# A change to a kernel

A Trainium2 kernel in raw Bass. Each change is traced through the code before it is run; then its result is given, and at the end why.

## The inputs

From the reference program:

~~~python
kernel_name = 'mk_xattn_ffn_d4_seqx_r8_d6fe4b'
~~~

The reference program's inputs, by name, type and shape:

~~~text
x: float32 [16, 56, 128]
ctx_1024: float32 [16, 1500, 128]
mask_BxS2_bk0: bool [16, 1500]
L0_xattn_Wq: float32 [128, 128]
L0_ffn_Wg: float32 [128, 8]
L0_ffn_bg: float32 [8]
L0_ffn_W1: float32 [8, 128, 512]
L0_ffn_b1: float32 [8, 512]
L0_ffn_W2: float32 [8, 512, 128]
L0_ffn_b2: float32 [8, 128]
L1_xattn_Wq1: float32 [128, 128]
L1_xattn_Wk1: float32 [128, 128]
L1_xattn_Wv1: float32 [128, 128]
L1_xattn_Wq2: float32 [128, 128]
L1_xattn_Wk2: float32 [128, 128]
L1_xattn_Wv2: float32 [128, 128]
L1_xattn_fc1_w: float32 [128, 128]
L1_xattn_fc1_b: float32 [128]
L1_xattn_fc2_w: float32 [128, 128]
L1_xattn_fc2_b: float32 [128]
L1_xattn_ln1_g: float32 [128]
L1_xattn_ln1_b: float32 [128]
L1_xattn_ln2_g: float32 [128]
L1_xattn_ln2_b: float32 [128]
L1_xattn_ln3_g: float32 [128]
L1_xattn_ln3_b: float32 [128]
L1_ffn_w_gate: float32 [384, 128]
L1_ffn_w_up: float32 [384, 128]
L1_ffn_w_down: float32 [128, 384]
L2_xattn_Wq: float32 [128, 1024]
L2_xattn_bq: float32 [1024]
L2_xattn_Wv: float32 [128, 1024]
L2_xattn_bv: float32 [1024]
L2_xattn_Wfc: float32 [1152, 128]
L2_xattn_bfc: float32 [128]
L2_xattn_gamma: float32 [128]
L2_xattn_beta: float32 [128]
L2_ffn_Win: float32 [128, 64]
L2_ffn_bin_: float32 [64]
L2_ffn_W1: float32 [64, 16]
L2_ffn_b1: float32 [64, 16]
L2_ffn_W2: float32 [64, 16]
L2_ffn_b2: float32 [64]
L2_ffn_Wout: float32 [64, 128]
L2_ffn_bout: float32 [128]
L3_xattn_W_Q: float32 [128, 128]
L3_xattn_b_Q: float32 [128]
L3_xattn_W_K: float32 [128, 128]
L3_xattn_b_K: float32 [128]
L3_xattn_W_V: float32 [128, 128]
L3_xattn_b_V: float32 [128]
L3_xattn_W_O: float32 [128, 128]
L3_xattn_b_O: float32 [128]
L3_ffn_router_w: float32 [128, 8]
L3_ffn_w1: float32 [8, 128, 512]
L3_ffn_b1: float32 [8, 512]
L3_ffn_w2: float32 [8, 512, 128]
L3_ffn_b2: float32 [8, 128]
L3_ffn_gamma: float32 [8, 128]
L3_ffn_beta: float32 [8, 128]
~~~

## The kernel

This version passes the check below. Parts that the changes do not touch are left out, as marked.

~~~python
from contextlib import ExitStack
import numpy as np
import concourse.bass as bass
from concourse import mybir
F32 = mybir.dt.float32
F32R = mybir.dt.float32r
I32 = mybir.dt.int32
U8 = mybir.dt.uint8
ALU = mybir.AluOpType
ACT = mybir.ActivationFunctionType
X_AXIS = mybir.AxisListType.X
XY_AXES = mybir.AxisListType.XY
BATCH, TOK, D = 16, 56, 128
PAIRS = BATCH // 2
HALF = 64
KEYS = 1500
CHUNK = 125
CHUNKS = KEYS // CHUNK
EVEN = CHUNK // 16 * 16
BANKS = 3
# ... lines 21 to 29 left out
QBLOCK = 32
# ... lines 31 to 33 left out
HALF_TOK = BATCH // 2 * TOK
SETS = 4
# ... lines 36 to 72 left out
class Stack:
# ... lines 74 to 76 left out
    def sem(self, ctx, name):
        sem = ctx.enter_context(self.nc.semaphore(f"{self.stage}_{name}"))
# ... lines 79 to 94 left out
    def sb(self, ctx, name, shape, dt=F32):
        return ctx.enter_context(self.nc.sbuf_tensor(f"{self.stage}_{name}", shape, dt))
# ... lines 97 to 105 left out
    chain(v.scalar_tensor_tensor(out=out, in0=tt, scalar=2.25, in1=out, op0=ALU.add, op1=ALU.mult))
    chain(v.tensor_tensor(y2, out, out, ALU.mult))
    chain(v.tensor_tensor(tt, y2, far, ALU.mult))
    chain(v.scalar_tensor_tensor(out=y2, in0=tt, scalar=5.0 / 3.0, in1=tt, op0=ALU.add, op1=ALU.mult))
    chain(v.scalar_tensor_tensor(out=out, in0=y2, scalar=1.25, in1=out, op0=ALU.add, op1=ALU.mult))
def layer_norm(v, chain, dst, src, w, eps, ready=None):
# ... lines 112 to 128 left out
class Kernel(Stack):
# ... lines 130 to 132 left out
    def setup(self):
        nc, t = self.nc, self.t
        self.stage = "init"
        with ExitStack() as ctx:
            zeroed, marked, x_in, step = (self.sem(ctx, n) for n in ("zeroed", "marked", "x_in", "step"))
            X, ident, blockm, valid, pick, rowmask, kidx, e_idx, ones = (
# ... lines 139 to 180 left out
    def local_attention(self, stage, self_keys, load_ahead=None):
        nc, t = self.nc, self.t
        self.stage = stage
        X, XN, ident, blockm, PS = self.X, self.XN, self.ident, self.blockm, self.PS
        scale = 1.0 / np.sqrt(8.0) if self_keys else 1.0 / np.sqrt(float(D))
        with ExitStack() as ctx:
# ... lines 187 to 190 left out
            S = self.sb(ctx, "S", [128, PAIRS, 128])
# ... lines 192 to 273 left out
            def _(act):
                act.wait_ge(fold_ps, 1)
                act.copy(fold[:, :], PS[:, 7, 0:128]).then_inc(fold_in, 1)
                for k in range(2):
                    act.wait_ge(xt_ps, k + 1)
                    act.copy(flat(XT)[:, 512 * k:512 * k + 512], PS[:, k, :]).then_inc(xt_in, 1)
# ... lines 280 to 284 left out
                for k in range(2):
                    act.wait_ge(pt_ps, k + 1)
                    act.copy(flat(PT)[:, 512 * k:512 * k + 512], PS[:, k, :]).then_inc(pt_in, 1)
                for k in range(2):
                    act.wait_ge(o_ps, k + 1)
                    act.copy(flat(OT)[:, 512 * k:512 * k + 512], PS[:, 2 + k, :]).then_inc(o_in, 1)
            @block.vector
            def _(v):
# ... lines 293 to 299 left out
                if self_keys:
# ... lines 301 to 303 left out
                    v.tensor_reduce(red[:, 3, :], S[:, :, :], X_AXIS, ALU.add).then_inc(cnt_in, 1)
# ... lines 305 to 320 left out
                v.tensor_tensor(S[:, :, :], S[:, :, :], red[:, 0, :].unsqueeze(2).to_broadcast([128, PAIRS, 128]),
                                ALU.subtract).then_inc(s_ready, 1)
# ... lines 323 to 340 left out
    def moe(self, stage, final, ahead=(), home=None):
        nc, t = self.nc, self.t
        self.stage = stage
        X, XN, ident, PS = self.X, self.XN, self.ident, self.PS
        W1, W2 = (t["L3_ffn_w1"], t["L3_ffn_w2"]) if final else (t["L0_ffn_W1"], t["L0_ffn_W2"])
        B1 = t["b1T3"] if final else t["b1T0"]
        with ExitStack() as ctx:
# ... lines 348 to 360 left out
            add = self.sb(ctx, "add", [EXPERTS, D])
# ... lines 362 to 479 left out
            def _(act):
                for k in range(2):
                    act.wait_ge(xt_ps, k + 1)
                    act.copy(flat(XT)[:, 512 * k:512 * k + 512], PS[:, k, :]).then_inc(xt_in, 1)
                for k in range(2):
                    act.copy(flat(XTh)[:, 512 * k:512 * k + 512], PS[:, k, :]).then_inc(xth_in, 1)
# ... lines 486 to 536 left out
            def _(v):
                chain = Chain(v, step)
                layer_norm(v, chain, XN, X, ln, 1e-5, xn_ready)
                for k in range(2):
                    v.wait_ge(xth_in, k + 1)
                    v.tensor_tensor(flat(XTl)[:, 512 * k:512 * k + 512], PS[:, k, :],
                                    flat(XTh)[:, 512 * k:512 * k + 512], ALU.subtract).then_inc(xtl_in, 1)
# ... lines 544 to 600 left out
    def gates(self, v, chain, logits, lg, red, G, l_ready, p_ready, final, bias):
        shape = [128, PAIRS, EXPERTS]
        wide = lambda r: r.unsqueeze(2).to_broadcast(shape)
# ... lines 604 to 609 left out
        v.tensor_tensor(less, L, wide(red[:, 0, :]), ALU.subtract).then_inc(l_ready, 1)
# ... lines 611 to 627 left out
    def layer_one(self, l2):
        t = self.t
        self.stage = "l1"
        with ExitStack() as whole:
# ... lines 632 to 639 left out
            def load_ahead(sp):
# ... lines 641 to 643 left out
                sp.dma_start(col[:, :], t["L1_xattn_fc1_b"].unsqueeze(1)).then_inc(w_in, 16)
# ... lines 645 to 657 left out
    def cross_attention(self, w, col, row, gb, w_in, W, WQ, ffn_in, l2):
        nc, t = self.nc, self.t
        self.stage = "l1c"
        X, XN, ident, PS = self.X, self.XN, self.ident, self.PS
        scale = 1.0 / float(np.sqrt(8.0))
        with ExitStack() as ctx:
# ... lines 664 to 668 left out
            P = l2.P
# ... lines 670 to 674 left out
            COUNT, LENGTH, TOP, BIAS, SUM, INV = range(6)
# ... lines 676 to 780 left out
            def _(act):
                act.wait_ge(fold_ps, 1)
                act.copy(fold[:, :], PS[:, 7, 0:128]).then_inc(fold_in, 1)
                for k in range(2):
                    act.wait_ge(xt_ps, k + 1)
                    act.copy(flat(XT)[:, 512 * k:512 * k + 512], PS[:, k, :]).then_inc(xt_in, 1)
                for k in range(2):
                    act.wait_ge(qt_ps, k + 1)
                    act.copy(flat(QT)[:, 512 * k:512 * k + 512], PS[:, 2 + k, :]).then_inc(qt_in, 1)
                def one(n, u, known):
# ... lines 791 to 797 left out
                    if live(known, 0, PAIRS):
# ... lines 799 to 801 left out
                        act.activation(P[u][:, :], P[u][:, :], ACT.Exp, bias=small[:, BIAS, u:u + 1],
                                       scale=scale, accum_out=small[:, SUM, u:u + 1]).then_inc(p_in, 1)
                for n in range(PAIRS + 1):
                    one(n, n % 2, n)
                for k in range(2):
                    act.wait_ge(ot_ps, k + 1)
                    act.copy(flat(QT)[:, 512 * k:512 * k + 512], PS[:, k, :]).then_inc(ot_in, 1)
                for k in range(2):
                    act.wait_ge(xt_ps, k + 3)
                    act.copy(flat(XT)[:, 512 * k:512 * k + 512], PS[:, 4 + k, :]).then_inc(xt_in, 1)
# ... lines 812 to 816 left out
            def _(v):
# ... lines 818 to 822 left out
                def one(n, u, known):
                    if live(known, 0, PAIRS):
# ... lines 825 to 830 left out
                        v.tensor_scalar(Pv, E, 0.0, None, ALU.not_equal, ALU.add,
                                        accum_out=small[:, COUNT, u:u + 1]).then_inc(cnt_in, 1)
# ... lines 833 to 870 left out
    def dequantised_weights(self, v, chain, W, WQ, wmax):
        wb = W[:, :].rearrange("p (n k) -> p n k", k=QBLOCK)
        wq = WQ[:, :].rearrange("p (n k) -> p n k", k=QBLOCK)
        wide = lambda r: r.unsqueeze(2).to_broadcast([128, 3 * FFN1 // QBLOCK, QBLOCK])
# ... lines 875 to 890 left out
        b.cT, b.c = self.sb(ctx, "cT", [128, KEYS]), self.sb(ctx, "c", [CHUNK, CHUNKS * D])
        b.both = both = self.sb(ctx, "cTs", [128, 2 * KEYS + 2 * HEADS * D], F32R)
# ... lines 893 to 898 left out
    def head_weights(self, ctx, b):
# ... lines 900 to 904 left out
        two, part = 2 * KEYS, CHUNKS * D
# ... lines 906 to 914 left out
    def load_head_weights(self, sp, b):
# ... lines 916 to 922 left out
        sp.dma_start(b.bo[:, :], t["L2_xattn_bfc"].unsqueeze(1)).then_inc(b.w_in, 16)
    def load_features(self, sp, b, n):
        s = n % SLOTS
        for par in range(2):
            sp.dma_start(b.feats[s][par], self.t["ctxT"][2 * n + par]).then_inc(b.feat_in[s], 16)
# ... lines 928 to 934 left out
    def load_context(self, sp, b, n):
        one = bass.ds(n, 1)
        sp.dma_start(b.cT[:, :], self.t["ctxT"][one].rearrange("a d k -> d (a k)")).then_inc(b.raw_in, 16)
        sp.dma_start(b.c[:, :].rearrange("k (c d) -> k c d", d=D), self.t["ctx_1024"][one].rearrange(
            "a (c k) d -> k (a c) d", k=CHUNK)).then_inc(b.raw_in, 16)
    def quantised_ffn(self, WQ, l2):
        nc, t = self.nc, self.t
        self.stage = "l1q"
        X, XN, ident, PS = self.X, self.XN, self.ident, self.PS
        with ExitStack() as ctx:
# ... lines 945 to 962 left out
            part = lambda a, b: a[:, b // 2, b % 2, :]
# ... lines 964 to 1044 left out
            def _(act):
# ... lines 1046 to 1052 left out
                for g in range(4):
                    act.wait_ge(b_ps, 2 * (g // 2) + 2)
                    act.copy(four(l2.BHh, g), bank(3 + g))
                    act.copy(four(BHf[:, :], g), bank(3 + g)).then_inc(b_in, 1)
                def joined(g, n):
                    act.wait_ge(b_ps, 4 + 2 * (g // 2) + 2)
                    act.copy(four(l2.CH[:, :, :].rearrange("p h d -> p (h d)"), g), bank(n)).then_inc(b_in, 1)
                for dst, ps, done in ((Gt, g_ps, g_in), (U, u_ps, u_in)):
                    for i, b in enumerate(ORDER):
                        act.wait_ge(ps, i + 1)
                        act.copy(part(dst, b), PS[:, b, 0:HALF_TOK]).then_inc(done, 1)
# ... lines 1064 to 1073 left out
                act.copy(bvT[:, :], PS[:, 6, 8:16]).then_inc(bias_in, 1)
                for j in range(GCHUNKS):
                    act.wait_ge(u1_in, j + 1)
                    act.activation(chunk(U, j), chunk(U, j), ACT.Identity, bias=minus[:, 0:1]).then_inc(u2_in, 1)
                act.wait_ge(o1_in, 1)
                act.activation(half(U, 0), half(U, 0), ACT.Identity, bias=minus[:, 0:1]).then_inc(o_ready, 1)
            @block.vector
            def _(v):
# ... lines 1082 to 1097 left out
                def low_products(g):
                    v.wait_ge(b_in, 2 * (g // 2) + 2)
                    v.tensor_tensor(l2.BHl[:, 512 * g:512 * g + 512], BHf[:, 512 * g:512 * g + 512],
                                    l2.BHh[:, 512 * g:512 * g + 512], ALU.subtract).then_inc(bl_in, 1)
# ... lines 1102 to 1126 left out
                def top_of(n, m):
                    v.tensor_reduce(red[:, n:n + 1], most[:, n, 0:m], X_AXIS, ALU.max).then_inc(top_in, 1)
# ... lines 1129 to 1190 left out
    def unit_ffn(self):
        nc, t = self.nc, self.t
        self.stage = "l2f"
        X, XN, ident, PS = self.X, self.XN, self.ident, self.PS
        JJ = INNER // 2
        with ExitStack() as ctx:
# ... lines 1197 to 1206 left out
            S = self.sb(ctx, "S", [128, PAIRS * 128])
# ... lines 1208 to 1216 left out
            def _(sp):
                for par in range(2):
                    rows = slice(M2 * par, M2 * par + M2)
                    sp.dma_start(win[:, par, :], t["L2_ffn_Win"]).then_inc(w_in, 16)
                    sp.dma_start(bin_[rows, :], t["L2_ffn_bin_"].unsqueeze(1)).then_inc(w_in, 16)
# ... lines 1222 to 1224 left out
                sp.dma_start(b2[:, :], t["L2_ffn_b2"].unsqueeze(1)).then_inc(w_in, 16)
                sp.dma_start(bout[:, :], t["L2_ffn_bout"].unsqueeze(1)).then_inc(w_in, 16)
# ... lines 1227 to 1254 left out
            def _(act):
                for k in range(2):
                    act.wait_ge(xt_ps, k + 1)
                    act.copy(XT[:, 512 * k:512 * k + 512], PS[:, k, :]).then_inc(xt_in, 1)
# ... lines 1259 to 1297 left out
    def project_heads(self, b, heads):
        nc, t = self.nc, self.t
        self.stage = "l2fold"
        X, XN, ident, PS = self.X, self.XN, self.ident, self.PS
        scale = 1.0 / float(np.sqrt(64.0))
        with ExitStack() as ctx:
            XTh, XTl = (self.sb(ctx, n, [128, PAIRS, 128], F32R) for n in ("XTh", "XTl"))
            ln = self.norm_scratch(ctx)
            xn_ready, xt_ps, xt_in, xtl_in, q_ps, q_in, ql_in, step = (self.sem(ctx, n) for n in (
# ... lines 1307 to 1310 left out
            def _(pe):
# ... lines 1312 to 1316 left out
                for n in range(2 * HEADS):
# ... lines 1318 to 1326 left out
                    pe.matmul(q, b.BHl[:, D * h:D * h + D], high, start=False, stop=True).then_inc(q_ps, 1)
            def queries(n):
                dst = heads(n % 2)[:, :, n // 2, :]
                src = PS[:, 4 + n % 4, 0:HALF_TOK].rearrange("p (b q) -> p b q", q=TOK)
                return dst, src
            @block.scalar
            def _(act):
                act.wait_ge(b.raw_in, 32)
                act.copy(b.cTh[:, 0, :], b.cT[:, :]).then_inc(b.high_in, 1)
                act.copy(b.cc[:, 0, :, 0, :], b.c[:, :].rearrange("k (c d) -> k c d", d=D)).then_inc(b.high_in, 1)
                for k in range(2):
                    act.wait_ge(xt_ps, k + 1)
                    act.copy(flat(XTh)[:, 512 * k:512 * k + 512], PS[:, 2 + k, :]).then_inc(xt_in, 1)
                    act.copy(flat(b.XT)[:, 512 * k:512 * k + 512], PS[:, 2 + k, :]).then_inc(xt_in, 1)
                for n in range(0, 2 * HEADS, 2):
                    act.wait_ge(q_ps, n + 1)
# ... lines 1343 to 1346 left out
            def _(g):
# ... lines 1348 to 1354 left out
                for k in range(2):
                    some = slice(k * (CHUNKS // 2), (k + 1) * (CHUNKS // 2))
# ... lines 1357 to 1359 left out
            def _(v):
                chain = Chain(v, step)
                layer_norm(v, chain, XN, X, ln, 1e-5, xn_ready)
                for k in range(2):
                    v.wait_ge(xt_in, 2 * k + 2)
                    v.tensor_tensor(flat(XTl)[:, 512 * k:512 * k + 512], PS[:, 2 + k, :],
                                    flat(XTh)[:, 512 * k:512 * k + 512], ALU.subtract).then_inc(xtl_in, 1)
                for n in range(1, 2 * HEADS, 2):
                    v.wait_ge(q_ps, n + 1)
# ... lines 1369 to 1371 left out
    def attend(self, b):
        nc, t = self.nc, self.t
        self.stage = "l2att"
        QP, QH, QL, cT, c, cTh, cTl, cc, P = b.QP, b.QH, b.QL, b.cT, b.c, b.cTh, b.cTl, b.cc, b.P
        raw_in, high_in, split = b.raw_in, b.high_in, b.split
        load_context = lambda sp, n: self.load_context(sp, b, n)
        ident, PS = self.ident, self.PS
        with ExitStack() as ctx:
# ... lines 1380 to 1414 left out
            def _(g):
                chain = Chain(g, split_step)
                def low_part(slot, k):
                    half = slice(k % 2 * (KEYS // 2), (k % 2 + 1) * (KEYS // 2))
                    some = slice(k % 2 * (CHUNKS // 2), (k % 2 + 1) * (CHUNKS // 2))
# ... lines 1420 to 1426 left out
                def split_query(n, m):
# ... lines 1428 to 1432 left out
                    g.tensor_tensor(QL[m % 2][:, :], QP[:, at], QH[m % 2][:, :], ALU.subtract).then_inc(q_in, 1)
# ... lines 1434 to 1448 left out
                batch_pair(BATCH // 2 - 1, True)
            @block.tensor
            def _(pe):
                def one(n, u, known):
                    s, s1 = u % 2, (u + 1) % 2
                    if live(known, 0, TILES):
# ... lines 1455 to 1457 left out
                        for g in range(BANKS):
# ... lines 1459 to 1466 left out
                    if live(known, 1, TILES):
                        pe.wait_ge(pn_in, n)
                        for g in range(BANKS):
                            for j in range(4):
                                at = CHUNK * (4 * g + j)
                                mm = pe.transpose(PS[0:CHUNK, 3 * s1 + g, 128 * j:128 * j + 128],
                                                  P[s1][:, at:at + CHUNK], ident[:, :])
# ... lines 1474 to 1512 left out
            def _(act):
                def high_part(slot, k):
                    if k == 0:
                        act.copy(cTh[:, slot, :], cT[:, :]).then_inc(high_in, 1)
                    else:
                        act.copy(cc[:, slot, :, 0, :], c[:, :].rearrange("k (c d) -> k c d", d=D)
                                 ).then_inc(high_in, 1)
                def one(n, u, known):
                    s, s1 = u % 2, (u + 1) % 2
                    if live(known, 1, TILES):
# ... lines 1523 to 1525 left out
                        for g in range(BANKS):
                            act.wait_ge(pt_ps, 3 * n - 2 + g)
                            act.copy(PT[:, 4 * g:4 * g + 4, PLACE[u1], 0, :],
                                     PS[0:CHUNK, 3 * s1 + g, :].rearrange("k (c r) -> k c r", r=128)
                                     ).then_inc(hi_in, 1)
                    if live(known, 0, TILES):
# ... lines 1532 to 1535 left out
                        Pv = P[s][:, :].rearrange("p (b k) -> p b k", b=BANKS)
                        act.activation(Pv, PS[:, 3 * s:3 * s + 3, 0:BANK_KEYS], ACT.Exp,
                                       bias=neg[:, s:s + 1], accum_out=total[:, s:s + 1]).then_inc(p_in, 1)
                    back, size, chunks = piece(u)
                    if size == 2 and chunks[0] > 0 and live(known, back, TILES):
                        a = (u - back) % UNROLL
                        act.wait_ge(o_ps, n - back + 2)
                        if PLACE[a] < PLACE[a + 1]:
                            act.copy(QP[:, bass.ds((n - back) * 128, 256)], PS[:, bank(a), 0:256]
                                     ).then_inc(pair_in, 2)
                        else:
                            for j in range(2):
                                act.copy(QP[:, bass.ds((n - back + j) * 128, 128)],
# ... lines 1549 to 1557 left out
            def _(v):
                def one(n, u, known):
# ... lines 1560 to 1565 left out
                    if live(known, 1, TILES):
                        at = PLACE[(u - 1) % UNROLL]
                        for g in range(BANKS):
                            v.wait_ge(hi_in, 3 * n - 2 + g)
                            v.tensor_tensor(PT[:, 4 * g:4 * g + 4, at, 1, :],
                                            PS[0:CHUNK, 3 * s1 + g, :].rearrange("k (c r) -> k c r", r=128),
                                            PT[:, 4 * g:4 * g + 4, at, 0, :], ALU.subtract
# ... lines 1573 to 1589 left out
    def combine(self, b, heads, tokens):
# ... lines 1591 to 1593 left out
        X, XN, ident, PS = self.X, self.XN, self.ident, self.PS
        with ExitStack() as ctx:
            ZT = self.sb(ctx, "ZT", [128, BATCH, HALF])
# ... lines 1597 to 1603 left out
            def _(sp):
                for k, name in enumerate(("gamma", "beta")):
                    sp.dma_start(gb[:, k, :], t["L2_xattn_" + name].partition_broadcast(128)).then_inc(gb_in, 16)
            @block.tensor
            def _(pe):
                for g in range(2):
                    z = PS[:, g, 0:HALF_TOK]
# ... lines 1611 to 1615 left out
                for g in range(2):
                    pe.wait_ge(zt_in, g + 1)
                    for j in range(4):
                        mm = pe.transpose(PS[:, 2 + g, 128 * j:128 * j + 128],
                                          ZT[:, 8 * g + 2 * j:8 * g + 2 * j + 2, :].rearrange("p a q -> p (a q)"),
                                          ident[:, :])
                    mm.then_inc(z_ps, 1)
            @block.scalar
            def _(act):
                act.wait_ge(zeroed, 1)
                for g in range(2):
                    act.wait_ge(zt_ps, g + 1)
                    act.activation(ZT[:, 8 * g:8 * g + 8, 0:TOK],
                                   PS[:, g, 0:HALF_TOK].rearrange("p (b q) -> p b q", q=TOK), ACT.Identity,
# ... lines 1630 to 1641 left out
    def small_head_attention(self):
        t = self.t
        self.stage = "l3"
        with ExitStack() as whole:
            OC = self.sb(whole, "OC", [128, BATCH, SETS, TOK])
# ... lines 1647 to 1650 left out
            self.join_sets(OC, cout, WOS)
    def attend_sets(self, OC, cout, WOS, wos_in):
        nc, t = self.nc, self.t
        self.stage = "l3att"
        X, XN, ident, PS = self.X, self.XN, self.ident, self.PS
        scale = 1.0 / float(np.sqrt(8.0))
        GROUPS = BATCH * SETS
# ... lines 1658 to 1663 stand in the diff
            Q3 = QM[0:96, :].rearrange("p (g b q) -> p g b q", g=SETS, b=BATCH)
            maskb = QM[96:96 + BATCH, 0:KEYS]
            QB = [self.sb(ctx, f"QB{s}", [99, SETS, SET_ROWS], F32R) for s in range(2)]
            KS = [self.sb(ctx, f"KS{s}", [99, SETS, KEYS], F32R) for s in range(2)]
            VS = [self.sb(ctx, f"VS{s}", [CHUNK, CHUNKS, SETS, SETS, VCOLS]) for s in range(2)]
            cT = [self.sb(ctx, f"cT{s}", [128, KEYS]) for s in range(2)]
            SEL = self.sb(ctx, "SEL", [128, SETS, QUAD])
            den, inv = (self.sb(ctx, n, [128, SETS, TOK]) for n in ("den", "inv"))
            kh, kl = ([self.sb(ctx, f"{n}{s}", [128, KEYS], F32R) for s in range(2)] for n in ("kh", "kl"))
            BM = self.sb(ctx, "BM", [96, SETS])
            parts = self.sb(ctx, "parts", [HROWS, 2, 2, BANKS])
# ... lines 1675 to 1686 stand in the diff
            somew = self.sb(early, "somew", [BATCH, 128])
            fcol = self.sb(early, "fcol", [128, BATCH])
            ln = self.norm_scratch(early)
            early.close()
            P = [self.sb(ctx, f"P{s}", [CHUNK, CHUNKS, SET_ROWS]) for s in range(2)]
            (w_in, q_w_in, mask_raw, ones_in, cleared, xn_ready, step, maskf_in, some_in, f_ps, fcol_in,
             xt_ps, xt_in, q_ps, t2_in, qh_in, q3_in, maskb_in) = (self.sem(ctx, n) for n in (
                 "w_in", "q_w_in", "mask_raw", "ones_in", "cleared", "xn_ready", "step", "maskf_in",
                 "some_in", "f_ps", "fcol_in", "xt_ps", "xt_in", "q_ps", "t2_in", "qh_in", "q3_in",
                 "maskb_in"))
            (k_ps, kh_in, kl_in, v_ps, vh_in, den_ps, den_in, inv_in, on_in, qb_in, sr_ps, top_in, hi_in, negs_in, t_ps, m_in,
             st_ps, p_in, o_ps, o_in) = (self.sem(ctx, n) for n in (
                 "k_ps", "kh_in", "kl_in", "v_ps", "vh_in", "den_ps", "den_in", "inv_in", "on_in", "qb_in", "sr_ps", "top_in",
# ... lines 1700 to 1702 left out
            ct_in = [self.sem(ctx, f"ct_in{s}") for s in range(2)]
# ... lines 1704 to 1707 left out
            queries = lambda n: Q3[0:96, n // 2, 8 * (n % 2):8 * (n % 2) + 8, :]
            wide = lambda ap: ap.rearrange("p (b q) -> p b q", q=TOK)
            @block.sync
            def _(sp):
                sp.dma_start(mask8[:, :], t["mask"]).then_inc(mask_raw, 16)
                sp.dma_start(wk[:, :], t["L3_xattn_W_K"]).then_inc(w_in, 16)
                sp.dma_start(cT[0][:, :], t["ctxT"][0]).then_inc(ct_in[0], 16)
                sp.dma_start(bk[:, :], t["L3_xattn_b_K"].unsqueeze(1)).then_inc(w_in, 16)
                sp.dma_start(wv[:, :], t["L3_xattn_W_V"]).then_inc(w_in, 16)
# ... lines 1717 to 1735 stand in the diff
                        sp.wait_ge(maskb_in, 1)
                    if b >= 2:
                        sp.wait_ge(st_ps, 2 * SETS * (b - 1))
                    sp.dma_start(KS[s][96:97, :, :].bitcast(F32),
                                 maskb[b:b + 1, :].bitcast(F32).unsqueeze(1).to_broadcast([1, SETS, KEYS])
                                 ).then_inc(mask_in[s], 16)
                    for g in range(SETS):
                        for r, src, done in ((0, kh[s], kh_in), (1, kh[s], kh_in), (2, kl[s], kl_in)):
# ... lines 1744 to 1749 stand in the diff
                        sp.wait_ge(cleared, 1)
                        for h in range(SETS):
                            sp.dma_start(WOS[QUAD * h:QUAD * h + 8, :, :], t["L3_xattn_W_O"].rearrange(
                                "(g h j) d -> h j g d", g=SETS, h=SETS)[h]).then_inc(wos_in, 16)
                    if b + 2 < BATCH:
                        sp.wait_ge(v_ps, BANKS * (b + 1))
                        sp.dma_start(cT[b % 2][:, :], t["ctxT"][b + 2]).then_inc(ct_in[b % 2], 16)
                    if b + 1 < BATCH:
                        remap(b + 1)
                sp.wait_ge(wos_in, 16 * SETS)
            def project_keys(pe, s, i, bank):
                pe.matmul(PS[:, bank, 0:BANK_KEYS], wk[:, :], cT[s][:, BANK_KEYS * i:BANK_KEYS * i + BANK_KEYS],
                          start=True, stop=True).then_inc(k_ps, 1)
            def project_values(pe, s, i, bank):
                for j in range(4):
                    at = CHUNK * (4 * i + j)
                    mm = pe.matmul(PS[0:CHUNK, bank, 128 * j:128 * j + 128], cT[s][:, at:at + CHUNK], wv[:, :],
                                   start=True, stop=True)
                mm.then_inc(v_ps, 1)
            @block.tensor
            def _(pe):
                pe.wait_ge(w_in, 48)
# ... lines 1772 to 1795 stand in the diff
                    late = g == 1 and (known is None or SETS < known < GROUPS)
                    weighs = g == SETS - 1 and live(known, 2 * SETS - 1, GROUPS)
                    def rows(places):
                        s = u // SETS
                        for p in places:
                            half, i = p // BANKS, p % BANKS
                            if p == 0:
# ... lines 1803 to 1807 left out
                                pe.wait_ge(qb_in, n + 1)
# ... lines 1809 to 1812 left out
                            elif p == 5:
                                if known is None or known >= 1:
                                    pe.wait_ge(top_in, 6 * n)
                                if g < BANKS and more:
                                    pe.wait_ge(kl_in, b * BANKS + BANKS + g + 1)
# ... lines 1818 to 1823 left out
                    def turned(part):
                        s, a = (u - 1) % UNROLL // SETS, (u - 1) % SETS
                        if part == 0:
                            pe.wait_ge(m_in, n)
                        if known is None or known - 1 + part > 0:
                            pe.wait_ge(p_in, 2 * n - 2 + part)
                        for k in range(PART):
                            if k == 4 and part == 0:
                                if late:
                                    pe.wait_ge(vh_in, b * BANKS + BANKS)
                                if g >= 2 and more:
                                    pe.wait_ge(vh_in, b * BANKS + BANKS + g - 1)
                            at = CHUNK * (PART * part + k)
# ... lines 1837 to 1839 left out
                    def maxima():
# ... lines 1841 to 1843 left out
                        for half in range(2):
                            mm = pe.transpose(PS[0:3, 6 + (u - 1) % 2, 256 + HROWS * half:256 + HROWS * half + HROWS],
                                              negs[:, (u - 1) % 2, half, :].bitcast(F32), ident[0:HROWS, 0:HROWS])
                        mm.then_inc(t_ps, 1)
                    def values():
# ... lines 1849 to 1852 left out
                        pe.wait_ge(vh_in, (n - 2) // SETS * BANKS + BANKS)
# ... lines 1854 to 1867 left out
                    if g < BANKS and more:
                        if g == 0:
                            pe.wait_ge(ct_in[1 - u // SETS], (b + 1) // 2 * 16 + 16)
# ... lines 1871 to 1878 left out
                    if late or g >= 2 and more:
                        if known is None or known >= 2:
                            pe.wait_ge(p_in, 2 * n - 2)
                        if late:
                            project_values(pe, u // SETS, 2, 5)
                        else:
                            project_values(pe, 1 - u // SETS, g - 2, 5)
# ... lines 1886 to 1897 left out
            def high_keys(act, b, s, i, bank):
                act.wait_ge(k_ps, b * BANKS + i + 1)
                act.activation(kh[s][:, BANK_KEYS * i:BANK_KEYS * i + BANK_KEYS], PS[:, bank, 0:BANK_KEYS],
                               ACT.Identity, bias=bk[:, 0:1]).then_inc(kh_in, 1)
            heads = lambda s, i: VS[s][:, 4 * i:4 * i + 4, :, :, :].rearrange(
                "p k g h c -> p (k g h) c")
            def values_out(act, b, s, i, bank):
                src = PS[0:CHUNK, bank, :].rearrange("p (x j) -> p x j", j=8)
                act.wait_ge(v_ps, b * BANKS + i + 1)
                act.copy(heads(s, i)[:, :, 0:8], src).then_inc(vh_in, 1)
# ... lines 1908 to 1914 stand in the diff
                act.wait_ge(cleared, 1)
                values_out(act, 0, 0, 0, 3)
# ... lines 1917 to 1927 stand in the diff
                    def powers(part):
                        act.wait_ge(st_ps, 2 * n - 1 + part)
                        if part == 0 and (known is None or known >= 3):
                            act.wait_ge(o_ps, n - 2)
                        act.activation(
                            P[s][:, PART * part:PART * part + PART, :].rearrange("p (i j) r -> p i (j r)", j=2),
                            PS[0:CHUNK, 3:6, 0:2 * SET_ROWS], ACT.Exp).then_inc(p_in, 1)
                    def outputs():
                        a = (u - 2) % SETS
                        act.wait_ge(o_ps, n - 1)
                        act.copy(OC[:, bass.ds((n - 2) // SETS, 1), a, :], PS[:, 6 + u % 2, 0:TOK].unsqueeze(1)
                                 ).then_inc(o_in, 1)
                    g, more = u % SETS, known is None or known < GROUPS - SETS
                    if g < BANKS and more:
                        high_keys(act, b + 1, 1 - u // SETS, g, SIDE)
                    if g == SETS - 1 and live(known, 2 * SETS - 1, GROUPS):
# ... lines 1944 to 1946 left out
                        act.copy(den[:, :, :].rearrange("p g q -> p (g q)"), PS[:, SIDE, 0:SET_ROWS]
                                 ).then_inc(den_in, 1)
                    if g >= 2 and more:
                        values_out(act, b + 1, 1 - u // SETS, g - 2, 5)
                    if g == 1 and (known is None or SETS < known < GROUPS):
                        values_out(act, b, u // SETS, 2, 5)
# ... lines 1953 to 1960 left out
            def _(g):
# ... lines 1962 to 1970 left out
                for r in range(3):
                    rows = BM[32 * r:32 * r + 32, :]
                    chain(g.affine_select(out=rows, in_=rows, compare_op=ALU.is_ge, fill=0.0, base=0,
                                          pattern=[[-8, SETS]], channel_multiplier=1))
                    chain(g.affine_select(out=rows, in_=rows, compare_op=ALU.is_ge, fill=0.0, base=7,
                                          pattern=[[8, SETS]], channel_multiplier=-1))
# ... lines 1977 to 1996 stand in the diff
                        if known != 0:
                            g.wait_ge(sr_ps, 6 * n)
                        settle(g, self.passed)
                        block_queries(b + 1, 1 - u // SETS, x)
                    if x == 0 and live(known, 2 * SETS, GROUPS):
                        g.wait_ge(inv_in, (n - SETS) // SETS * 2)
# ... lines 2003 to 2006 left out
                g.wait_ge(on_in, BATCH)
            @block.vector
            def _(v):
                chain = Chain(v, step)
                def low_keys(b, s, i, bank):
                    at = slice(BANK_KEYS * i, BANK_KEYS * i + BANK_KEYS)
                    v.wait_ge(kh_in, b * BANKS + i + 1)
# ... lines 2014 to 2042 stand in the diff
                def one(n, u, known):
                    b, g = n // SETS, u % SETS
                    now = live(known, 0, GROUPS)
                    def tops(places):
                        for p in places:
                            half, i = p // BANKS, p % BANKS
                            v.wait_ge(sr_ps, 6 * n + p + 1)
                            v.tensor_reduce(parts[:, u % 2, half, i:i + 1], PS[0:HROWS, PLACES[p], 0:BANK_KEYS],
                                            X_AXIS, ALU.max, negate=True).then_inc(top_in, 1)
# ... lines 2052 to 2060 left out
                    if g < BANKS and (known is None or known < GROUPS - SETS):
                        low_keys(b + 1, 1 - u // SETS, g, SIDE)
# ... lines 2063 to 2065 left out
                    if half is not None and live(known, 2 * SETS - 1 + half, GROUPS):
# ... lines 2067 to 2069 left out
                        some = slice(SETS // 2 * half, SETS // 2 * half + SETS // 2)
                        v.reciprocal(inv[:, some, :], den[:, some, :]).then_inc(inv_in, 1)
                    if now:
                        tops((4, 5))
                    if now:
# ... lines 2075 to 2077 left out
                        v.tensor_reduce(negs[:, u % 2, :, 1], parts[:, u % 2, :, :], X_AXIS, ALU.min)
                        v.tensor_reduce(negm[:, u % 2, :], parts[:, u % 2, :, :], X_AXIS, ALU.min
                                        ).then_inc(hi_in, 1)
                        v.wait_ge(hi_in, n + 1)
                        v.tensor_tensor(negs[:, u % 2, :, 2], negm[:, u % 2, :], negs[:, u % 2, :, 1],
                                        ALU.subtract).then_inc(negs_in, 1)
                run_steps(v, GROUPS, LAG, UNROLL, one, peeled=1)
    def join_sets(self, OC, cout, WOS):
        nc = self.nc
        self.stage = "l3comb"
        X, ident, PS = self.X, self.ident, self.PS
        with ExitStack() as ctx:
            ZT = self.sb(ctx, "ZT", [128, BATCH, HALF])
# ... lines 2091 to 2097 left out
            def _(pe):
                for h in range(2):
                    for g in range(SETS):
                        mm = pe.matmul(PS[:, 4 + h, 0:HALF_TOK], WOS[:, g, :], OC[:, 8 * h:8 * h + 8, g, :],
# ... lines 2102 to 2104 left out
                for h in range(2):
                    pe.wait_ge(zt_in, h + 1)
                    for j in range(4):
                        mm = pe.transpose(PS[:, 6 + h, 128 * j:128 * j + 128],
                                          ZT[:, 8 * h + 2 * j:8 * h + 2 * j + 2, :].rearrange("p a q -> p (a q)"),
                                          ident[:, :])
                    mm.then_inc(z_ps, 1)
            @block.scalar
            def _(act):
                for h in range(2):
                    act.wait_ge(zt_ps, h + 1)
                    act.activation(ZT[:, 8 * h:8 * h + 8, 0:TOK],
                                   PS[:, 4 + h, 0:HALF_TOK].rearrange("p (b q) -> p b q", q=TOK), ACT.Identity,
# ... lines 2118 to 2138 left out
def xattn_ffn_layers(nc, t, out):
    k = Kernel(nc, t, out)
    with ExitStack() as ctx:
# ... lines 2142 to 2144 left out
        k.ident, k.blockm, k.valid, k.pick, k.ones = (
            k.sb(ctx, n, [128, 128]) for n in ("ident", "blockm", "valid", "pick", "ones"))
        k.rowmask, k.kidx = k.sb(ctx, "rowmask", [128, 1]), k.sb(ctx, "kidx", [128, HALF])
        k.e_idx = k.sb(ctx, "e_idx", [128, PAIRS, EXPERTS])
        k.PS = ctx.enter_context(nc.psum_tensor("PS", [128, 8, 512], F32))
        k.setup()
        k.local_attention("l0a", False)
        with ExitStack() as whole:
            l2 = k.head_buffers(whole)
            with ExitStack() as early:
                k.head_weights(early, l2)
# ... lines 2156 to 2168 left out
def arrange(inputs):
# ... lines 2170 to 2173 left out
    a["ctxT"] = turned("ctx_1024", (0, 2, 1))
# ... lines 2175 to 2188 left out
def kernel(**inputs):
# ... lines 2190 to 2195 left out
    out = nc.dram_tensor("out_x", (BATCH, TOK, D), F32, kind="ExternalOutput").ap()
# ... lines 2197 to 2199 left out
~~~

## The check

Each version is built for the chip and then run in the instruction-level simulator with its race detector on. The run must end, and the outputs must be finite and agree with the reference within bounds. A version can fail by a data race, a semaphore race, a deadlock, NaN or inf, wrong values, a read of memory that it has not written, or a refusal by the build. The simulator fills memory that was never written with NaN and refuses most reads of bytes that still belong to an earlier tile. The race detector takes semaphore waits and drains, with what follows from them, as order. Queue order serves between TensorE's matmuls and transposes, except in the row-tile case below; on another engine it does not order a compute instruction's write after an earlier compute instruction's read, whatever the distance. It also counts as data races, when nothing orders them, two engines on one PSUM bank and 32-partition quadrant, reads included; two matmuls from different row tiles of one tiling mode into one bank and quadrant; and two Pool instructions in which different Q7 cores both read or both write the same 16 partitions, the cores being counted from each operand's start partition. A wait on an engine's compute instruction covers its earlier compute instructions. Most reads of SBUF or PSUM bytes last written under another tensor's name are refused, padding included.

## Change 1, to the kernel above

~~~diff
--- before.py
+++ after.py
@@ -1658,6 +1658,7 @@
         LAG, UNROLL = 5, 2 * SETS
         HROWS = SET_ROWS // 2
         PLACES = (0, 2, 0, 2, 0, 1)
+        TURNS = (0, 2, 4, 6, 1, 3, 5, 7)
         SIDE = 1
         with ExitStack() as ctx:
             QM = self.sb(ctx, "QM", [96 + BATCH, SETS * BATCH * TOK], F32R)
@@ -1675,12 +1676,13 @@
             negm = self.sb(ctx, "negm", [HROWS, 2, 2])
             negs = self.sb(ctx, "negs", [HROWS, 2, 2, 3], F32R)
             wk, wv, bk = (self.sb(ctx, n, [128, m]) for n, m in (("wk", 128), ("wv", 128), ("bk", 1)))
+            t2 = [self.sb(ctx, f"t2_{i}", [96, HALF_TOK]) for i in range(2 * SETS)]
             early = ctx.enter_context(ExitStack())
             XT = self.sb(early, "XT", [128, PAIRS, 128])
             WQ3 = self.sb(early, "WQ3", [128, SETS, 3, 32])
             bq3 = self.sb(early, "bq3", [96, SETS])
             wo, bv, bo = (self.sb(early, n, [128, m]) for n, m in (("wo", 128), ("bv", 1), ("bo", 1)))
-            t2 = [self.sb(early, f"t2_{s}", [96, HALF_TOK]) for s in range(2)]
+            rowq = self.sb(early, "rowq", [SETS, 3, 32])
             mask8 = self.sb(early, "mask8", [BATCH, KEYS], U8)
             maskf = self.sb(early, "maskf", [BATCH, KEYS])
             some = self.sb(early, "some", [BATCH, 2])
@@ -1717,19 +1719,18 @@
                 for r in range(3):
                     sp.dma_start(WQ3[:, :, r, :], t["L3_xattn_W_Q"].rearrange("i (g r) -> i g r", r=32)
                                  ).then_inc(q_w_in, 16)
-                    for g in range(SETS):
-                        sp.dma_start(bq3[32 * r:32 * r + 32, g:g + 1],
-                                     t["L3_xattn_b_Q"][32 * g:32 * g + 32].unsqueeze(1)).then_inc(q_w_in, 16)
+                sp.dma_start(rowq[:, :, :], t["L3_xattn_b_Q"].rearrange("(g r) -> g r", r=32).unsqueeze(1)
+                             .to_broadcast([SETS, 3, 32])).then_inc(q_w_in, 16)
                 sp.dma_start(wo[:, :], t["L3_xattn_W_O"]).then_inc(q_w_in, 16)
                 sp.dma_start(bv[:, :], t["L3_xattn_b_V"].unsqueeze(1)).then_inc(q_w_in, 16)
                 sp.dma_start(bo[:, :], t["L3_xattn_b_O"].unsqueeze(1)).then_inc(q_w_in, 16)
                 one_row = lambda p, m: self.ones[0:p, 0:CHUNK].unsqueeze(1).to_broadcast([p, m, CHUNK])
-                for s in range(2):
+                def ones_keys(s):
                     sp.dma_start(KS[s][97:99, :, :].bitcast(F32).rearrange("p g (c k) -> p (g c) k", k=CHUNK),
                                  one_row(2, SETS * CHUNKS)).then_inc(ones_in, 16)
+                for s in range(2):
                     sp.dma_start(QB[s][96:97, :, :].bitcast(F32).rearrange("p g (c k) -> p (g c) k", k=HROWS),
                                  one_row(1, 2 * SETS)[:, :, 0:HROWS]).then_inc(ones_in, 16)
-                sp.dma_start(cT[1][:, :], t["ctxT"][1]).then_inc(ct_in[1], 16)
                 def remap(b):
                     s = b % 2
                     if b == 0:
@@ -1744,6 +1745,10 @@
                             sp.wait_ge(done, BANKS * b + BANKS)
                             sp.dma_start(KS[s][32 * r:32 * r + 32, g, :].bitcast(F32),
                                          src[32 * g:32 * g + 32, :].bitcast(F32)).then_inc(ks_in[s][g], 16)
+                        if b == 0 and g == 0:
+                            ones_keys(0)
+                            ones_keys(1)
+                            sp.dma_start(cT[1][:, :], t["ctxT"][1]).then_inc(ct_in[1], 16)
                 remap(0)
                 for b in range(BATCH):
                     if b == 0:
@@ -1772,24 +1777,27 @@
                 pe.wait_ge(ct_in[0], 16)
                 for i in range(BANKS):
                     project_keys(pe, 0, i, i)
-                for i in range(BANKS):
-                    project_values(pe, 0, i, 3 + i)
+                project_values(pe, 0, 0, 3)
                 for k in range(2):
                     pe.wait_ge(xn_ready, k + 1)
                     for j in range(4):
                         mm = pe.transpose(PS[:, 6 + k, 128 * j:128 * j + 128], XN[:, 4 * k + j, :], ident[:, :])
                     mm.then_inc(xt_ps, 1)
-                pe.wait_ge(q_w_in, 16 * (3 + 3 * SETS + 3))
+                pe.wait_ge(q_w_in, 16 * (3 + 1 + 3))
                 pe.wait_ge(kl_in, 1)
                 pe.wait_ge(some_in, 1)
                 pe.matmul(PS[:, 0, 0:BATCH], somew[:, :], ident[0:BATCH, 0:BATCH], start=True, stop=True)
+                pe.transpose(PS[0:96, 0, 2 * BATCH:2 * BATCH + SETS], rowq[:, :, :].rearrange("g a r -> g (a r)"),
+                             ident[0:SETS, 0:SETS])
                 pe.matmul(PS[:, 0, BATCH:BATCH + 1], wo[:, :], bv[:, :], start=True, stop=True).then_inc(f_ps, 1)
                 pe.wait_ge(xt_in, 2)
-                for n in range(2 * SETS):
-                    if n >= 2:
-                        pe.wait_ge(t2_in, n - 1)
-                    pe.matmul(PS[0:96, 6 + n % 2, 0:HALF_TOK], WQ3[:, n // 2, :, :].rearrange("p a r -> p (a r)"),
+                for i, n in enumerate(TURNS):
+                    if i >= 2:
+                        pe.wait_ge(t2_in, i - 1)
+                    pe.matmul(PS[0:96, 6 + i % 2, 0:HALF_TOK], WQ3[:, n // 2, :, :].rearrange("p a r -> p (a r)"),
                               tokens(n % 2), start=True, stop=True).then_inc(q_ps, 1)
+                    if i in (1, 2):
+                        project_values(pe, 0, i, 3 + i)
                 def one(n, u, known):
                     b = n // SETS
                     g, more = u % SETS, known is None or known < GROUPS - SETS
@@ -1908,7 +1916,7 @@
             @block.scalar
             def _(act):
                 act.wait_ge(mask_raw, 16)
-                act.copy(maskf[:, :], mask8[:, :]).then_inc(maskf_in, 1)
+                act.activation(maskf[:, :], mask8[:, :], ACT.Identity, accum_out=some[:, 0:1]).then_inc(maskf_in, 1)
                 act.wait_ge(w_in, 48)
                 for i in range(BANKS):
                     high_keys(act, 0, 0, i, i)
@@ -1917,11 +1925,11 @@
                 for k in range(2):
                     act.wait_ge(xt_ps, k + 1)
                     act.copy(flat(XT)[:, 512 * k:512 * k + 512], PS[:, 6 + k, :]).then_inc(xt_in, 1)
-                for i in range(1, BANKS):
-                    values_out(act, 0, 0, i, 3 + i)
-                for n in range(2 * SETS):
-                    act.wait_ge(t2_in, n + 1)
-                    act.copy(queries(n), wide(t2[n % 2][:, :])).then_inc(qh_in, 1)
+                for i, n in enumerate(TURNS):
+                    act.wait_ge(t2_in, i + 1)
+                    act.copy(queries(n), wide(t2[i][:, :])).then_inc(qh_in, 1)
+                    if i in (2, 3):
+                        values_out(act, 0, 0, i - 1, 2 + i)
                 def one(n, u, known):
                     b = n // SETS
                     s = (u - 1) % 2
@@ -1977,20 +1985,23 @@
                 chain(g.affine_select(out=SEL[:, :, :], in_=SEL[:, :, :], compare_op=ALU.not_equal, fill=1.0,
                                       base=1 - VCOLS, pattern=[[-QUAD, SETS], [0, QUAD]], channel_multiplier=1))
                 g.sem_inc(cleared, 1)
-                def low_queries(n):
-                    g.wait_ge(qh_in, n + 1)
-                    g.tensor_tensor(queries(n)[32:64], wide(t2[n % 2][32:64, :]), queries(n)[32:64], ALU.subtract
-                                    ).then_inc(q3_in, 1)
+                def low_queries(i):
+                    part = queries(TURNS[i])[32:64]
+                    g.wait_ge(qh_in, i + 1)
+                    g.tensor_tensor(part, wide(t2[i][32:64, :]), part, ALU.subtract).then_inc(q3_in, 1)
                 def block_queries(b, s, x):
                     g.tensor_tensor(
                         QB[s][0:96, x, :].rearrange("p (h q) -> p h q", q=TOK),
                         Q3[0:96, x, bass.ds(b, 1), :].to_broadcast([96, SETS, TOK]),
                         BM[:, :].unsqueeze(2).to_broadcast([96, SETS, TOK]), ALU.mult).then_inc(qb_in, 1)
-                for n in range(2 * SETS):
-                    low_queries(n)
-                g.wait_ge(q3_in, 2 * SETS)
                 for x in range(SETS):
+                    low_queries(x)
+                    g.wait_ge(q3_in, x + 1)
                     block_queries(0, 0, x)
+                    g.wait_ge(qb_in, x + 1)
+                for i in range(SETS, 2 * SETS):
+                    low_queries(i)
+                    g.wait_ge(q3_in, i + 1)
                 def one(n, u, known):
                     b, x = n // SETS, u % SETS
                     if known is None or known < GROUPS - SETS:
@@ -2014,29 +2025,26 @@
                     v.scalar_tensor_tensor(out=kl[s][:, at], in0=PS[:, bank, 0:BANK_KEYS], scalar=bk[:, 0:1],
                                            in1=kh[s][:, at], op0=ALU.add, op1=ALU.subtract).then_inc(kl_in, 1)
                 layer_norm(v, chain, XN, X, ln, 1e-5, xn_ready)
+                low_keys(0, 0, 0, 0)
                 v.wait_ge(maskf_in, 1)
-                chain(v.tensor_reduce(some[:, 0:1], maskf[:, :], X_AXIS, ALU.min))
-                chain(v.tensor_scalar(some[:, 1:2], some[:, 0:1], -1.0, 1.0, ALU.mult, ALU.add))
+                chain(v.tensor_scalar(some[:, 1:2], some[:, 0:1], KEYS - 0.5, None, ALU.is_lt))
                 v.tensor_copy(somew[:, :], some[:, 1:2].to_broadcast([BATCH, 128])).then_inc(some_in, 1)
+                for i in range(1, BANKS):
+                    low_keys(0, 0, i, i)
                 v.tensor_scalar(maskb[:, :], maskf[:, :], some[:, 1:2], HIDDEN, ALU.mult, ALU.mult
                                 ).then_inc(maskb_in, 1)
-                for i in range(BANKS):
-                    low_keys(0, 0, i, i)
                 v.wait_ge(f_ps, 1)
+                v.tensor_copy(bq3[:, :], PS[0:96, 0, 2 * BATCH:2 * BATCH + SETS])
                 v.tensor_scalar(cout[:, :], PS[:, 0, BATCH:BATCH + 1], bo[:, 0:1], None, ALU.add)
                 v.tensor_scalar(fcol[:, :], PS[:, 0, 0:BATCH], scale, None, ALU.mult).then_inc(fcol_in, 1)
                 v.wait_ge(fcol_in, 1)
-                def scaled(n):
-                    v.wait_ge(q_ps, n + 1)
-                    if n >= 2:
-                        v.wait_ge(q3_in, n - 1)
+                for i, n in enumerate(TURNS):
+                    v.wait_ge(q_ps, i + 1)
                     v.scalar_tensor_tensor(
-                        out=wide(t2[n % 2][:, :]), in0=wide(PS[0:96, 6 + n % 2, 0:HALF_TOK]),
+                        out=wide(t2[i][:, :]), in0=wide(PS[0:96, 6 + i % 2, 0:HALF_TOK]),
                         scalar=bq3[:, n // 2:n // 2 + 1],
                         in1=fcol[0:96, 8 * (n % 2):8 * (n % 2) + 8].unsqueeze(2).to_broadcast([96, 8, TOK]),
                         op0=ALU.add, op1=ALU.mult).then_inc(t2_in, 1)
-                for n in range(2 * SETS):
-                    scaled(n)
                 v.wait_ge(cleared, 1)
                 v.wait_ge(t2_in, 2 * SETS)
                 v.memset(PS[:, 6:8, 0:TOK], 0.0).then_inc(blank, 1)
~~~

### Trace

1. Hunks in order.
 - `TURNS` is a new order of the eight query products.
 - `t2` goes from two tiles in `early` to eight in `ctx`; `rowq` [4, 3, 32] joins `early`.
 - SP: one broadcast load of `b_Q` replaces 12 small loads. The ones for `KS` and the first `cT[1]` load move into `remap(0)`, after `g == 0`.
 - PE: value products 1 and 2 (banks 4, 5) move into the query loop, and a transpose of `rowq` goes into bank 0, columns 32:36.
 - ACT: the mask copy gains `accum_out`, and the value copies of banks 4 and 5 move after turns 2 and 3.
 - Pool: low parts and first blocks alternate.
 - DVE: mask and key work is reordered, `bq3` comes from PSUM, and the `q3_in` waits go.

2. Space. Each `t2` is 448*4 = 1792 B, so `ctx` grows by 14336 B while `early` loses 3584 B and gains 384 B. The named large tiles are: QM 14336, QB 7168, KS 48000, cT 12000, kh and kl 24000, OC 14336, P 21504. With the new t2 these come to about 152 KiB. `VCOLS` and some owners are not printed, so a full total cannot be formed. Nothing printed brings it near the roughly 208 KiB the Trainium skill gives as usable.

3. Is any `early` byte still in use when `P` overwrites it? `P` is first written by ACT in `powers`, after ACT's prologue has waited for `t2_in` 8. That covers DVE's reads of `fcol`, `bq3`, `bo` and the masks, and through `q_ps` 8 PE's reads of `XT`, `WQ3`, `rowq`, `wo`, `bv`, `somew`. Pool may still be reading `t2` for turns 2 to 7, but `t2` is in `ctx` now, outside `P`. No overlap remains.

4. `rowq` and the count. `q_w_in` receives three `WQ3` loads, one `rowq`, and `wo`, `bv`, `bo`: 7 * 16 = 112, equal to `16 * (3 + 1 + 3)`. The transpose takes [4, 96] with `ident[0:4, 0:4]` and gives [96, 4]: column g, partition 32r+k holds b_Q[32g+k], which is what the 12 loads built. Columns 0:16, 16:17 and 32:36 of bank 0 are disjoint and nothing accumulates. Could the K=16 product and the K=4 transpose fall in different row tiles? Both operands start at partition 0, so the row tile is the same.

5. Bank 0 conflicts. PE waits `kl_in` 1, that is DVE's `low_keys(0, 0, 0, 0)`, which itself waited `kh_in` 1. Both readers of bank 0 are finished. `f_ps` is on the last PE instruction, so DVE's three reads follow all three writes. The copy to `bq3` precedes `fcol`, and `v.wait_ge(fcol_in, 1)` covers it before its use as a scalar.

6. Mask flag. The old value was 1 - min(mask). Now the sum over 1500 zeros and ones is exact in fp32: a full row gives 1500, not below 1499.5, hence 0; any zero gives 1. `maskf_in` is on the accumulating activation, and `chain` orders `some[:, 1:2]` before `somew` and `maskb`. Values match.

7. Query loop. At i = 0 and 1 PE has `xt_in` 2, so banks 6 and 7 are free. At i = 2 it waits `t2_in` 1, meaning bank 6 has been read; at i = 7 it waits `t2_in` 6, freeing bank 7. DVE at turn i writes its own `t2[i]`, so the dropped `q3_in` wait guarded a reuse that no longer exists. `bq3` uses n // 2 and `fcol` n % 2, both from `TURNS`. The final memset of banks 6 and 7 follows `t2_in` 8.

8. Values. PE emits `project_values` i = 1 into bank 4 and i = 2 into bank 5. ACT after turn 2 calls `values_out(act, 0, 0, 1, 4)` waiting `v_ps` 2, and after turn 3 `(…, 2, 5)` waiting `v_ps` 3. PE reaches i = 2 needing only `t2_in` 1, which does not depend on ACT's value copies of banks 4 and 5, so no cycle forms.

9. Can PE overwrite bank 5 before the value copy has read it? Block 0 needs only turn 0 now, so `qb_in` no longer covers ACT's later prologue. Banks 3 to 5 are first rewritten by `turned` at n = 1. Before it, at n = 0, place 5 waits `kl_in` at b*3+3+0+1 = 4. That increment comes from `low_keys(1, …)`, after `kh_in` 4, which ACT issues in `one(0)` behind its whole prologue. `pe.wait_ge(kl_in, b * BANKS + BANKS + g + 1)` closes this.

10. Pool. `low_queries(0)` waits `qh_in` 1 and writes partitions 32:64 of group 0, batches 0 to 7. Counted from start partition 32 those are cores 0 and 1, whereas `block_queries` from partition 0 reaches them with cores 2 and 3. The Trainium skill warns that consecutive Pool instructions are no barrier between cores. `g.wait_ge(q3_in, x + 1)` stands before each block and `g.wait_ge(qb_in, x + 1)` before the next low part; turns 4 to 7 each end with a `q3_in` wait, the last at 8. `TURNS[x]` = 2x gives group x, and block x reads batch 0 of group x, written by then. Later batches come after all eight.

11. SP. QB ones bring `ones_in` to 32, KS ones to 64, the old total. A hidden wait for 64 still means all four; the waiting line is left out. Before issuing them SP waits on `maskb_in` and the key counts. Those need DVE's norm, `maskf_in` and the three key halves, none of which needs `KS` or `cT[1]`. KS rows 97:99 are disjoint from rows 0:97. `cT[1]` is first read after `ct_in[1]` 16. Before reloading `cT[0]`, SP waits `v_ps` 3, reached at PE turn 2. No cycle shows.

12. Bank 1 (SIDE) is rewritten by keys at n = 0. DVE's `low_keys(0, 0, 1, 1)` precedes its t2 work, and PE holds `t2_in` 6, so that is ordered too.

13. No fault is found. The riskiest new accesses are the late read of bank 5, closed by the `kl_in` wait at n = 0, and Pool's alternation across cores, closed by the `q3_in` and `qb_in` waits. The residue is the unprinted `ones_in` wait and the full space total. The forecast is a pass.

Verdict before the run: it passes the check (chance of passing: 82 in 100).

### Result

The version passed the check. It also gave the right result on a Trainium2 chip.

## Why change 1 passed

A near version failed with a data race:

~~~text
RaceCondition: Serialization hazard (Pool instruction with Q7 core 2 reading SBUF partitions 32-47 then Pool instruction with Q7 core 0 reading SBUF partitions 32-47): the earlier instruction is Pool instruction #335 and engine Pool is only synchronized with Pool instructions through #334 when the current instruction issues; two Q7 cores both reading, or both writing, the same 16 SBUF partitions at the same time can corrupt data and hang the Pool engine (seen on trn2 hardware). Make the Pool engine wait for the earlier instruction's completion before it issues the current one.
Earlier instruction:
[cut]
~~~

From that version to this one:

~~~diff
--- before.py
+++ after.py
@@ -1999,7 +1999,8 @@
                     g.wait_ge(q3_in, x + 1)
                     block_queries(0, 0, x)
+                    g.wait_ge(qb_in, x + 1)
                 for i in range(SETS, 2 * SETS):
                     low_queries(i)
-                g.wait_ge(q3_in, 2 * SETS)
+                    g.wait_ge(q3_in, i + 1)
                 def one(n, u, known):
                     b, x = n // SETS, u % SETS
~~~

The easiest place to break was Pool's prologue, where the change alternates low parts and first blocks. `low_queries` works on `queries(TURNS[i])[32:64]`, an operand starting at partition 32, so core 0 takes partitions 32-47. `block_queries` reads `Q3[0:96, ...]` from partition 0, so core 2 takes the same partitions.

Each neighbouring pair therefore needs a wait in both directions. `g.wait_ge(q3_in, x + 1)` orders a low part before the block that follows it, and `g.wait_ge(qb_in, x + 1)` orders that block before the next low part.

The near version lacked the second wait. Its message names core 2, then core 0, both reading partitions 32-47, with Pool synchronized only through #334. That fits a block as #335, likely the first one, followed by a low part; the message is cut here before it shows the instructions. The `q3_in` wait covers the low part in front of the block and says nothing about the block itself.

The deciding rule, from the message, is that two Q7 cores must not both read or both write the same 16 partitions without a wait for the earlier completion. The other differing line, `g.wait_ge(q3_in, i + 1)` in this version, stands between low parts that all start at partition 32; no run shows it alone.

The trace in hindsight. The forecast was right. Step 10 decided it: it counted the cores from each operand's start and put a wait on both sides of every block, the hazard that the near run reports. Step 9's value for the bank 5 read recounts: `kl_in` 4 at n = 0 needs `kh_in` 4, which ACT issues after its prologue; the write to banks 3 to 5 in `turned` rests on partly left-out lines. Step 2 had no full total, step 6 took the mask as zeros and ones, and step 11 could not see the `ones_in` wait. The pass settles these for this build and these inputs.

To carry over. When a change interleaves Pool instructions whose operands start at different partitions, count the Q7 cores from each start and check for a completion wait in both directions, including from the wide instruction to the next narrow one.
